# A change to a kernel

A Trainium2 kernel in raw Bass. Each change is traced through the code before it is run; then its result is given, and at the end why.

## The inputs

From the reference program:

~~~python
kernel_name = 'mk_lm_tower_d1_tok_ids768_r4_c4c8c2'
~~~

The reference program's inputs, by name, type and shape:

~~~text
x: int32 [4, 512]
L0_tok_weight: float32 [50257, 192]
L0_attn_qkv_weight: float32 [576, 192]
L0_attn_qkv_bias: float32 [576]
L0_attn_proj_weight: float32 [192, 192]
L0_attn_proj_bias: float32 [192]
L0_ffn_in_weight: float32 [768, 192]
L0_ffn_in_bias: float32 [768]
L0_ffn_out_weight: float32 [768, 192]
~~~

## The kernel

This version passes the check below. Parts that the changes do not touch are left out, as marked.

~~~python
from contextlib import ExitStack
import concourse.bass as bass
from concourse import mybir
F32 = mybir.dt.float32
F32R = mybir.dt.float32r
BF16 = mybir.dt.bfloat16
I32 = mybir.dt.int32
U32 = mybir.dt.uint32
ALU = mybir.AluOpType
ACT = mybir.ActivationFunctionType
AX = mybir.AxisListType
P = 128
HEADS = 12
# ... lines 14 to 17 left out
HPU = 4
TILE_COLS = 32
PARTS = 3
PRODUCTS = 7
# ... lines 22 to 26 left out
def decoder_layer(nc, x, emb, qkv_w, qkv_b, proj_w, proj_b, ffn_w1, ffn_b1, ffn_w2, out):
    BATCH, SEQ = x.shape
    C = emb.shape[1]
    F = ffn_w1.shape[0]
    HD = C // HEADS
    SCALE = float(HD) ** -0.5
    CH = C // 2
    CB = C - P
    WIDE = P + 2 * CB
    TT = SEQ // P
    NT = BATCH * TT
    GROUPS = HEADS // HPU
    STACK = PRODUCTS * HD
    ROWS = STACK + PARTS
    KT = TT
    FT = F // P
    UNIT_CH = HPU * HD
    UNITS = BATCH * GROUPS
    BLOCKS = (((0, 0), (0, 1)), ((1, 0), (1, 1)), ((0, 2), (1, 2)))
    QKT = len(BLOCKS)
    qk_parts = nc.dram_tensor("qk_parts", [BATCH, QKT, PARTS, P, SEQ], BF16, kind="Internal").ap()
    out_t = out.rearrange("b (p t) c -> b p t c", p=P)
    with ExitStack() as ctx:
        def sb(name, shape, dt=F32):
            return ctx.enter_context(nc.sbuf_tensor(name, shape, dt))
        def sem(name):
            return ctx.enter_context(nc.semaphore(name))
        ps = ctx.enter_context(nc.psum_tensor("ps", [P, 8, 512], F32))
        ids = sb("ids", [P, NT], I32)
        h = sb("h", [P, NT, C])
        z = sb("z", [P, 2, TT, WIDE])
        stats = sb("stats", [P, NT, 6])
        mv = sb("mv", [P, NT, 2])
        rstd = sb("rstd", [P, NT])
# ... lines 61 to 66 stand in the diff
        def borrow(kt, at, *shape):
            room = prob[:, kt:kt + 2, :, :].rearrange("p k h n -> p (k h n)")
            return room[:, at:at + shape[0] * shape[1]].rearrange("p (a b) -> p a b", a=shape[0])
        wq_nat = borrow(0, 0, QKT, WIDE)
        w1_nat = borrow(0, QKT * WIDE, FT, WIDE)
        wv_nat = borrow(0, (QKT + FT) * WIDE, 2, WIDE)[0:CH]
        wp_nat = borrow(0, (QKT + FT + 2) * WIDE, 2, WIDE)[0:CH]
        qk32, rest = borrow(2, 0, QKT, SEQ), borrow(2, QKT * SEQ, QKT, SEQ)
        qkvT = [sb(f"qkvT_{n}", [P, 2, 3 * C], F32R) for n in ("hi", "lo")]
        projT = [sb(f"projT_{n}", [P, 2, C], F32R) for n in ("hi", "lo")]
        w1T = [sb(f"w1T_{n}", [P, 2, F], F32R) for n in ("hi", "lo")]
        w2 = sb("w2", [P, FT, C])
        w2s = [sb(f"w2_{n}", [P, FT, C], F32R) for n in ("hi", "lo")]
        vbias = sb("vbias", [P, C])
        pbias = sb("pbias", [P, C])
        X = [[sb(f"X{i}_{n}", [P, SEQ], F32R) for n in ("hi", "lo", "both")] for i in range(2)]
        b1 = sb("b1", [P, FT])
        qkb = sb("qkb", [P, QKT])
        qkb_s = sb("qkb_s", [P, QKT])
        qk_scale = sb("qk_scale", [P, QKT])
        xT = sb("xT", [P, 2, BATCH * SEQ])
# ... lines 88 to 98 left out
        cs = sb("cs", [P, 2])
        inv = sb("inv", [P, 2])
        parts = sb("parts", [P, 2, QKT, PARTS, SEQ], BF16)
        room = parts[:, :, :, :, :].rearrange("p a b c n -> p (a b c n)").bitcast(F32)
        a_cur = room[:, 0:TT * WIDE].rearrange("p (t c) -> p t c", t=TT)
        hid32 = room[:, TT * WIDE:TT * WIDE + 2 * SEQ].rearrange("p (m n) -> p m n", m=2)
        v_all = sb("v_all", [P, BATCH, KT, C])
# ... lines 106 to 111 stand in the diff
        mrows = sb("mrows", [PARTS * HPU, SEQ], BF16)
        o_sb = z[:, 1, 0:2, :].rearrange("p t c -> p (t c)")
        rden = sb("rden", [P, TT, HPU])
        hid = [sb(f"hid_{n}", [P, FT, SEQ], F32R) for n in ("hi", "lo")]
        newton = sb("newton", [P, 3, NT])
        ids_in = sem("ids_in")
        gathered = [sem(f"gathered{b}") for b in range(BATCH)]
        wq_in, wp_in, w1_in, small_in, w2_in = (sem(n) for n in ("wq_in", "wp_in", "w1_in", "small_in", "w2_in"))
        consts = sem("consts")
        stats_done, aggr_done, rstd_steps, z_done = (sem(n) for n in ("stats_done", "aggr_done", "rstd_steps", "z_done"))
        root_done, wv_in = sem("root_done"), sem("wv_in")
# ... lines 123 to 128 stand in the diff
        qkb_ready = sem("qkb_ready")
        x_hi_done, x_lo_done, qk_mm, qk_taken, v_mm, v_taken = (sem(n) for n in ("x_hi_done", "x_lo_done", "qk_mm", "qk_taken", "v_mm", "v_taken"))
        hi_done, rest_done, mid_done, lo_done = (sem(n) for n in ("hi_done", "rest_done", "mid_done", "lo_done"))
        stored = [[sem(f"stored{i}_{j}") for j in range(QKT)] for i in range(2)]
        qk_in = [sem(f"qk_in{g}") for g in range(GROUPS)]
        m_in = [sem(f"m_in{g}") for g in range(GROUPS)]
        vu_ready = sem("vu_ready")
        a_mm, a_read = sem("a_mm"), sem("a_read")
        m_parts, m_turned, m_taken = (sem(n) for n in ("m_parts", "m_turned", "m_taken"))
        b_mm, p_ready = sem("b_mm"), sem("p_ready")
        pv_done = sem("pv_done")
        o_taken, o_turned, rden_ready, attn_ready = (sem(n) for n in ("o_taken", "o_turned", "rden_ready", "attn_ready"))
        a_copied, a_turned, aT_hi, aT_lo, proj_mm, h1_ready = (sem(n) for n in ("a_copied", "a_turned", "aT_hi", "aT_lo", "proj_mm", "h1_ready"))
        stats2, aggr2, eps2, rstd2, z2_done, z_turned, zT_hi, zT_lo = (sem(n) for n in ("stats2", "aggr2", "eps2", "rstd2", "z2_done", "z_turned", "zT_hi", "zT_lo"))
        f1_mm, gelu_done, hid_hi, hid_lo, f2_mm, y_ready, y_out = (sem(n) for n in ("f1_mm", "gelu_done", "hid_hi", "hid_lo", "f2_mm", "y_ready", "y_out"))
        def nat(tile, rows, j, c):
            return tile[0:rows, j, c * P:(c + 1) * P]
        weight_jobs = [(wq_in, 96, [(nat(wq_nat, P, j, c), j * P) for j in range(QKT)], qkvT, c, 0) for c in range(2)]
        weight_jobs += [(wv_in, 16, [(nat(wv_nat, CH, j, c), c * C + j * CH) for c in range(2) for j in range(2)],
                         qkvT, None, 2 * C)]
        weight_jobs += [(wp_in, 16, [(nat(wp_nat, CH, j, c), c * C + j * CH) for c in range(2) for j in range(2)],
                         projT, None, 0)]
        weight_jobs += [(w1_in, 16, [(nat(w1_nat, P, 3 * k + j, c), j * P) for j in range(3)], w1T, c, 3 * k * P)
                        for c in range(2) for k in range(2)]
        JOB_COLS = 3 * P
        def job_views(n):
            _, _, _, dst, c, col = weight_jobs[n]
            bank = ps[:, 4 + n % 4, 0:JOB_COLS]
            if c is None:
# ... lines 158 to 163 stand in the diff
        M_DMAS = 16 * PARTS
        EARLY = ((0,) * (QKT + TT), (0,) * (QKT + TT), (0, 0, 0, 0, 0, 1, 1), (3, 3, 3, 2, 2, 2, 2))
        def wait_apart(engine, semaphore, value):
            engine.wait_ge(semaphore, value)
            engine.sem_inc(passed, 1)
        passed = sem("passed")
        block = ctx.enter_context(nc.Block())
        @block.sync
        def _(sp):
            sp.dma_start(ids[:, :].rearrange("p (b t) -> p b t", t=TT), x.rearrange("b (p t) -> p b t", t=TT)).then_inc(ids_in, 16)
            for tile, halves in enumerate(BLOCKS):
                for half, (side, g) in enumerate(halves):
                    row = side * C + g * UNIT_CH
                    sp.dma_start(wq_nat[half * UNIT_CH:(half + 1) * UNIT_CH, tile, 0:C],
                                 qkv_w[row:row + UNIT_CH, :].rearrange("(h d) c -> d h c", d=HD)).then_inc(wq_in, 16)
            sp.dma_start(wv_nat[:, :, 0:C], qkv_w[2 * C:3 * C, :].rearrange("(j p) c -> p j c", p=CH)).then_inc(wv_in, 16)
            sp.dma_start(wp_nat[:, :, 0:C], proj_w.rearrange("(j p) c -> p j c", p=CH)).then_inc(wp_in, 16)
            sp.dma_start(w1_nat[:, :, 0:C], ffn_w1.rearrange("(j p) c -> p j c", p=P)).then_inc(w1_in, 16)
            for tile, halves in enumerate(BLOCKS):
                for half, (side, g) in enumerate(halves):
                    row = side * C + g * UNIT_CH
                    sp.dma_start(qkb[half * UNIT_CH:(half + 1) * UNIT_CH, tile:tile + 1],
                                 qkv_b[row:row + UNIT_CH].rearrange("(h d o) -> d h o", d=HD, o=1),
                                 allow_slow_non_contiguous=True).then_inc(small_in, 16)
            sp.dma_start(vbias[:, :], qkv_b[2 * C:3 * C].rearrange("(a c) -> a c", a=1).broadcast_to([P, C])).then_inc(small_in, 16)
# ... lines 189 to 194 stand in the diff
                    sp.dma_start(qk_parts[b, tile].rearrange("n r s -> r n s"), parts[:, b % 2, tile, :, :]).then_inc(stored[b % 2][tile], 16)
            def load_unit(b, g):
                for to, side, (n, count, first, step) in [(QS[g], 0, run) for run in Q_RUNS] + [(KS[g], 1, run) for run in K_RUNS]:
                    tile, half = next((i, j) for i in range(QKT) for j in range(2) if BLOCKS[i][j] == (side, g))
                    rows = slice(half * UNIT_CH, (half + 1) * UNIT_CH)
                    last = first + (count if step else 1)
                    piece = qk_parts[bass.ds(b, 1), tile, first:last, rows, :].rearrange(
# ... lines 202 to 208 stand in the diff
            store_parts(0, (2,))
            store_parts(1)
            load_unit(0, 1)
            store_parts(2)
            sp.wait_ge(stored[0][2], 16)
            load_unit(0, 2)
            store_parts(3)
            for tile in range(QKT):
                for buffer in stored:
                    sp.wait_ge(buffer[tile], 16 * BATCH // 2)
            with sp.Fori(1, BATCH) as b:
                for g in range(GROUPS):
                    sp.wait_ge(b_mm, PAIRS * KT * (GROUPS * (b - 1) + g + 1))
                    load_unit(b, g)
            with sp.Fori(0, BATCH) as b:
                sp.wait_ge(y_ready, 2 + 2 * b + 2)
                sp.dma_start(out_t[bass.ds(b, 1), :, :, :].rearrange("o p t c -> p (o t) c"),
                             h[:, bass.ds(TT * b, TT), :]).then_inc(y_out, 16)
            sp.wait_ge(y_out, 16 * BATCH)
        @block.gpsimd
        def _(gp):
            gp.wait_ge(ids_in, 16)
            def gather(b):
                for t in range(b * TT, (b + 1) * TT):
                    gp.indirect_dma_start(
# ... lines 234 to 237 left out
            gp.memset(ident[:, :], 0.0).then_inc(consts, 1)
            gp.memset(ident16[:, :], 0.0).then_inc(consts, 1)
            gp.wait_ge(consts, 2)
            for m in (ident, ident16):
                gp.affine_select(out=m[:, :], in_=m[:, :], compare_op=ALU.not_equal, fill=1.0,
                                 base=0, pattern=[[-1, P]], channel_multiplier=1).then_inc(consts, 1)
# ... lines 244 to 249 stand in the diff
            gp.wait_ge(xmax_ready, 1)
            gp.tensor_tensor(xpow[:, :], xmax[:, :], powers[:, 0, :], ALU.pow).then_inc(xpow_ready, 1)
            for n in range(QKT * BATCH):
                b, tile = n // QKT, n % QKT
                gp.wait_ge(mid_done, n + 1)
                gp.tensor_tensor(parts[:, b % 2, tile, 2, :], rest[:, tile, :], parts[:, b % 2, tile, 1, :], ALU.subtract).then_inc(lo_done, 1)
            def copy_v(b, g):
                chs = slice(g * UNIT_CH, (g + 1) * UNIT_CH)
                gp.tensor_tensor(
                    VU[g][:, :, :, 0:HD],
                    v_all[:, bass.ds(b, 1), :, chs].rearrange("p o t (h c) -> p (o t) h c", c=HD),
# ... lines 261 to 267 stand in the diff
            gp.tensor_tensor(h[:, :, :], h[:, :, :], pbias[:, :].unsqueeze(1).broadcast_to([P, NT, C]),
                             ALU.add).then_inc(bias_added, 1)
            gp.wait_ge(w2_in, 16)
            gp.tensor_copy(w2s[0][:, :, :], w2[:, :, :]).then_inc(w2_hi_done, 1)
            gp.wait_ge(w2_hi_done, 1)
            gp.tensor_tensor(w2s[1][:, :, :], w2[:, :, :], w2s[0][:, :, :].bitcast(F32), ALU.subtract).then_inc(w2_lo_done, 1)
            with gp.Fori(1, BATCH) as b:
                for g in range(GROUPS):
                    gp.wait_ge(pv_done, KT + KT * (GROUPS * (b - 1) + g + 1))
                    copy_v(b, g)
            def rstd_of(b):
                wait_apart(gp, aggr2, TT * b + TT)
                gp.tensor_scalar(rstd[:, 0:TT], mv[:, 0:TT, 1], EPS, None, ALU.add).then_inc(eps2, 1)
                gp.wait_ge(eps2, b + 1)
                gp.tensor_tensor(rstd[:, 0:TT], rstd[:, 0:TT], minus_half[:, 0:TT], ALU.pow).then_inc(rstd2, 1)
            def copy_attn(b):
                gp.wait_ge(attn_ready, 1 + GROUPS * (b + 1))
                if not (isinstance(b, int) and b == 0):
                    gp.wait_ge(a_turned, 2 * b)
                rows = attn[:, bass.ds(GROUPS * b, GROUPS), :, :].rearrange("p g t c -> p t g c")
                gp.tensor_copy(a_cur[:, :, 0:P].rearrange("p t (g c) -> p t g c", g=2),
# ... lines 289 to 323 stand in the diff
                for c, to in ((0, X[b % 2][0]), (1, X[b % 2][2])):
                    act.activation(to[:, :], xT[:, c, b * SEQ:(b + 1) * SEQ], ACT.Copy,
                                   scale=inv[:, c:c + 1]).then_inc(x_hi_done, 1)
            def max_rows(b, g, first=False):
                act.wait_ge(m_turned, GROUPS * b + g + 1)
                if not first:
                    before = (b, g - 1) if g else (b - 1, GROUPS - 1)
                    act.wait_ge(m_in[before[1]], M_DMAS * (before[0] + 1))
                act.activation(mrows[:, :], ps[0:PARTS * HPU, 7, :].bitcast(BF16)[:, 0:SEQ],
                               ACT.Copy).then_inc(m_taken, 1)
                act.wait_ge(m_taken, GROUPS * b + g + 1)
                for n in range(PARTS):
                    act.dma_start(QS[g][STACK + n:STACK + n + 1, :, :], mrows[n * HPU:(n + 1) * HPU, :]).then_inc(m_in[g], 16)
            def qkv_out(b, first=False):
                for tile in range(QKT):
                    act.wait_ge(qk_mm, QKT * b + tile + 1)
                    if not first:
                        act.wait_ge(lo_done, QKT * (b - 1) + tile + 1)
                    if b >= 2:
                        act.wait_ge(stored[b % 2][tile], 16 * (b // 2))
                    act.activation(qk32[:, tile, :], ps[:, 2 + tile, :], ACT.Identity, bias=qkb_s[:, tile:tile + 1],
                                   scale=qk_scale[:, tile:tile + 1]).then_inc(qk_taken, 1)
                    act.activation(parts[:, b % 2, tile, 0, :], ps[:, 2 + tile, :], ACT.Identity, bias=qkb_s[:, tile:tile + 1],
                                   scale=qk_scale[:, tile:tile + 1]).then_inc(hi_done, 1)
                for t in range(TT):
                    act.wait_ge(v_mm, TT * b + t + 1)
# ... lines 350 to 355 stand in the diff
                qkv_out(b, first=b == 0)
            max_rows(0, 0, first=True)
            def exps(step, kt):
                for pair in range(PAIRS):
                    act.wait_ge(b_mm, PAIRS * step + pair + 1)
                    if pair == 0:
                        act.wait_ge(pv_done, step + 1)
                    act.activation(prob[:, kt, 2 * pair:2 * pair + 2, :],
                                   ps[:, 2 + 2 * pair:4 + 2 * pair, :], ACT.Exp).then_inc(p_ready, 1)
            def out_copy(unit):
                act.wait_ge(pv_done, KT + KT * (unit + 1))
                act.wait_ge(o_turned, 1 + unit)
                act.activation(o_sb[:, :], ps[:, 6, :], ACT.Copy).then_inc(o_taken, 1)
            exps(0, 0)
            def unit_exps(b, g, last=False):
                unit = GROUPS * b + g
                exps(KT * unit + 1, 1)
                exps(KT * unit + 2, 2)
                if not last:
                    nb, ng = (b, g + 1) if g + 1 < GROUPS else (b + 1, 0)
                    max_rows(nb, ng)
                exps(KT * unit + 3, 3)
# ... lines 378 to 383 left out
            for g in range(GROUPS):
                unit_exps(BATCH - 1, g, last=g == GROUPS - 1)
            def high(b, buffer, bank, ready, done):
                for c, to in ((0, buffer[0]), (1, buffer[2])):
                    act.wait_ge(ready, 2 * b + c + 1)
                    act.activation(to[:, :], ps[:, bank + c, :], ACT.Copy).then_inc(done, 1)
            def gelus(b):
                for m in range(FT):
                    act.wait_ge(f1_mm, FT * b + m + 1)
                    act.wait_ge(hid_lo, FT * b + m + 1)
                    act.activation(hid32[:, m % 2, :], ps[:, 4 + m % 2, :], ACT.Gelu, bias=b1[:, m:m + 1]).then_inc(gelu_done, 1)
# ... lines 395 to 398 left out
            gelus(BATCH - 2)
            high(BATCH - 1, X[1], 0, z_turned, zT_hi)
            gelus(BATCH - 1)
        @block.vector
        def _(dve):
            dve.memset(eps[:, :], EPS).then_inc(filled, 1)
# ... lines 405 to 430 stand in the diff
                if n < 2:
                    dve.tensor_reduce(wmax_p[:, 0, n:n + 1], bank, AX.X, ALU.max,
                                      apply_absolute_value=True).then_inc(wmax_steps, 1)
                if n == 2:
                    dve.tensor_reduce(wmax_p[:, 1, :], bank, AX.X, ALU.max,
                                      apply_absolute_value=True).then_inc(wmax_steps, 1)
                dve.tensor_tensor(lo, bank, hi.bitcast(F32), ALU.subtract).then_inc(w_lo_done, 1)
            def largest(b):
# ... lines 439 to 446 stand in the diff
                for t in here:
                    dve.bn_stats(stats[:, t, :], h[:, t, :]).then_inc(stats_done, 1)
                dve.wait_ge(stats_done, (b + 1) * TT)
                for t in here:
                    dve.bn_aggr(mv[:, t, :], stats[:, t, :]).then_inc(aggr_done, 1)
                y, v = rstd[:, b * TT:(b + 1) * TT], newton[:, 0, b * TT:(b + 1) * TT]
                e = newton[:, 1, b * TT:(b + 1) * TT]
                dve.wait_ge(aggr_done, TT * (b + 1))
                dve.tensor_scalar(v, mv[:, b * TT:(b + 1) * TT, 1], EPS, None, ALU.add).then_inc(rstd_steps, 1)
                dve.wait_ge(root_done, b + 1)
                dve.reciprocal(y, root[:, b * TT:(b + 1) * TT]).then_inc(rstd_steps, 1)
                dve.wait_ge(rstd_steps, 5 * b + 2)
                dve.tensor_tensor(e, v, y, ALU.mult).then_inc(rstd_steps, 1)
                dve.wait_ge(rstd_steps, 5 * b + 3)
                dve.scalar_tensor_tensor(e, e, -0.5, y, ALU.mult, ALU.mult).then_inc(rstd_steps, 1)
                dve.wait_ge(rstd_steps, 5 * b + 4)
# ... lines 463 to 473 stand in the diff
                else:
                    largest(b - 1)
            largest(BATCH - 1)
            dve.wait_ge(xmax_steps, BATCH)
            dve.tensor_reduce(xmax[:, :], xmax_b[:, :, :], AX.X, ALU.max).then_inc(xmax_ready, 1)
            dve.wait_ge(wpow_ready, 1)
            dve.wait_ge(xpow_ready, 1)
            dve.tensor_tensor(raw[:, :], xpow[:, :], wpow[:, :], ALU.mult).then_inc(cs_steps, 1)
            dve.wait_ge(cs_steps, 1)
            dve.tensor_scalar(raw43[:, :], raw[:, :], FOUR_THIRDS_DOWN, None, ALU.mult).then_inc(cs_steps, 1)
            dve.wait_ge(cs_steps, 2)
            dve.tensor_scalar(cs[:, :].bitcast(U32), raw43[:, :].bitcast(U32), EXPONENT_BITS, None,
                              ALU.bitwise_and).then_inc(cs_steps, 1)
            dve.wait_ge(cs_steps, 3)
            dve.reciprocal(inv[:, :], cs[:, :]).then_inc(cs_steps, 2)
            dve.wait_ge(cs_steps, 5)
            def row_maximum(n, head, t):
                dve.wait_ge(a_mm, n + 1)
                dve.tensor_reduce(negmax[:, t, head:head + 1], ps[:, t % 2, :], AX.X, ALU.max,
                                  negate=True).then_inc(a_read, 1)
            def split_maximum(unit):
                dve.wait_ge(a_read, HPU * TT * (unit + 1))
# ... lines 496 to 499 left out
                dve.tensor_tensor(negrest[:, :, :], negmax[:, :, :], mparts[:, :, 0, :], ALU.subtract).then_inc(m_parts, 1)
# ... lines 501 to 503 left out
                dve.tensor_tensor(mparts[:, :, 2, :], negrest[:, :, :], mparts[:, :, 1, :], ALU.subtract).then_inc(m_parts, 1)
            def smooth_lo(b):
                hi, lo, both = X[b % 2]
                tokens = slice(b * SEQ, (b + 1) * SEQ)
                dve.wait_ge(x_hi_done, 2 * b + 1)
                dve.scalar_tensor_tensor(lo[:, :], xT[:, 0, tokens], inv[:, 0:1], hi[:, :].bitcast(F32),
                                         ALU.mult, ALU.subtract).then_inc(x_lo_done, 1)
# ... lines 511 to 522 stand in the diff
                dve.wait_ge(hi_done, n)
                dve.tensor_tensor(rest[:, tile, :], qk32[:, tile, :], parts[:, b % 2, tile, 0, :], ALU.subtract).then_inc(rest_done, 1)
                dve.wait_ge(rest_done, n)
                dve.tensor_copy(parts[:, b % 2, tile, 1, :], rest[:, tile, :]).then_inc(mid_done, 1)
            def chunk_maximum(chunk):
                for t in range(TT):
                    row_maximum(TT * chunk + t, chunk % HPU, t)
            def early_maxima(n, count):
                for i in range(n, n + count):
                    row_maximum(i, i // TT % HPU, i % TT)
                    if i == HPU * TT - 1:
                        split_maximum(0)
                return n + count
            early = 0
            for b in range(BATCH):
                if b + 1 < BATCH:
                    smooth_lo(b + 1)
                for tile in range(QKT):
                    split(b, tile)
                    early = early_maxima(early, EARLY[b][tile])
                early = early_maxima(early, sum(EARLY[b][QKT:]))
            early_maxima(early, LEAD * TT - early)
            def normalise(unit):
                o = ps[:, 7, :].rearrange("p (t h c) -> p t h c", t=TT, h=HPU)
                dve.wait_ge(o_turned, 1 + unit + 1)
                dve.reciprocal(rden[:, :, :], o[:, :, :, HD:HD + 1].rearrange("p t h o -> p t (h o)")).then_inc(rden_ready, 1)
                dve.wait_ge(rden_ready, unit + 1)
                dve.tensor_tensor(
                    attn[:, bass.ds(unit, 1), :, :].rearrange("p o t (h d) -> p (o t) h d", d=HD), o[:, :, :, 0:HD],
                    rden[:, :, :].unsqueeze(3).broadcast_to([P, TT, HPU, HD]), ALU.mult).then_inc(attn_ready, 1)
# ... lines 553 to 559 left out
            def high(b, buffer, bank, ready, done):
                for c, to in ((0, buffer[0]), (1, buffer[2])):
                    dve.wait_ge(ready, 2 * b + c + 1)
                    dve.tensor_copy(to[:, :], ps[:, bank + c, :]).then_inc(done, 1)
            def low(b, buffer, bank, hi_done, done):
                hi, lo, both = buffer
                dve.wait_ge(hi_done, 2 * b + 1)
                dve.tensor_tensor(lo[:, :], ps[:, bank, :], hi[:, :].bitcast(F32), ALU.subtract).then_inc(done, 1)
                dve.wait_ge(hi_done, 2 * b + 2)
                dve.tensor_tensor(both[CB:P, :], ps[CB:P, bank + 1, :], both[CB:P, :].bitcast(F32),
                                  ALU.subtract).then_inc(done, 1)
            def residual(b, bank):
                for i in range(2):
                    rows = h[:, bass.ds(TT * b + 2 * i, 2), :]
# ... lines 574 to 580 left out
                for t in range(TT):
                    dve.bn_aggr(mv[:, t, :], stats[:, t, :]).then_inc(aggr2, 1)
# ... lines 583 to 586 left out
            def split_hidden(b, tiles):
                for m in tiles:
# ... lines 589 to 591 left out
                    dve.tensor_tensor(hid[1][:, m, :], hid32[:, m % 2, :], hid[0][:, m, :].bitcast(F32),
                                      ALU.subtract).then_inc(hid_lo, 1)
            def result(b, i):
                rows = h[:, bass.ds(TT * b + 2 * i, 2), :]
# ... lines 596 to 628 left out
        @block.tensor
        def _(pe):
            mm = pe.matmul
            pe.nop().then_inc(pv_done, KT)
            pe.nop().then_inc(o_turned, 1)
            pe.nop().then_inc(attn_ready, 1)
# ... lines 635 to 658 stand in the diff
                for t in tiles:
                    if not (first and t < 2):
                        pe.wait_ge(a_read, TT * chunk + t - 1)
                    mm(ps[:, t % 2, :], QS[g][0:STACK, head, t * P:(t + 1) * P], KS[g][0:STACK, head, :],
                       start=True, stop=True).then_inc(a_mm, 1)
            def turn_max(unit):
                pe.wait_ge(m_parts, 4 * unit + 4)
                pe.wait_ge(attn_ready, 1 if isinstance(unit, int) and unit == 0 else unit)
                for t in range(TT):
                    last = pe.transpose(ps[0:PARTS * HPU, 7, :].bitcast(BF16)[:, t * P:(t + 1) * P],
                                        mparts[:, t, :, :].rearrange("p a h -> p (a h)"), ident16[:, :])
                last.then_inc(m_turned, 1)
            def scores(b, g, kt, step, pairs=range(PAIRS), first=False):
                if kt == 0 and 0 in pairs:
                    pe.wait_ge(m_in[g], M_DMAS * (b + 1))
                for pair in pairs:
                    if not first:
                        pe.wait_ge(p_ready, PAIRS * (step - 1) + pair + 1)
                    for head in (2 * pair, 2 * pair + 1):
                        last = mm(ps[:, 2 + head, :], KS[g][:, head, kt * P:(kt + 1) * P], QS[g][:, head, :],
                                  start=True, stop=True)
                    last.then_inc(b_mm, 1)
            def weigh(unit, g, kt, first=False):
                pe.wait_ge(p_ready, PAIRS * (KT * unit + kt + 1))
# ... lines 683 to 685 left out
                for head in range(HPU):
                    last = mm(ps[head * TILE_COLS:(head + 1) * TILE_COLS, 6, :], VU[g][:, kt, head, :],
                              prob[:, kt, head, :], start=kt == 0, stop=kt == KT - 1)
                last.then_inc(pv_done, 1)
            def turn_out(unit, final=False):
# ... lines 691 to 693 left out
                for t in range(TT):
                    last = pe.transpose(ps[:, 7, t * P:(t + 1) * P], o_sb[:, t * P:(t + 1) * P], ident[:, :])
                last.then_inc(o_turned, 1)
            def at(b, g, steps):
                return b + (g + steps) // GROUPS, (g + steps) % GROUPS
            def chunk(b, g, ahead, tiles=range(TT), first=False):
# ... lines 700 to 702 left out
                scores_for_max(nb, ng, ahead % HPU, HPU * (GROUPS * b + g) + ahead, tiles, first)
            def step(b, g, kt):
                unit = GROUPS * b + g
                nb, ng = at(b, g, (kt + 1) // KT)
                more = not (isinstance(nb, int) and nb == BATCH)
                for pair in range(PAIRS):
                    if more:
                        scores(nb, ng, (kt + 1) % KT, KT * unit + kt + 1, (pair,))
# ... lines 711 to 716 left out
            def turn(rows, bank, done):
                for c in range(2):
                    for t in range(TT):
                        last = pe.transpose(ps[:, bank + c, t * P:(t + 1) * P], rows[:, t, c * P:(c + 1) * P], ident[:, :])
                    last.then_inc(done, 1)
            def turn_attn(b, bank):
                pe.wait_ge(a_copied, 2 * b + 2)
                if bank:
# ... lines 725 to 731 stand in the diff
                for t in range(TT):
                    for i, (w, c, n) in enumerate(WX):
                        last = mm(ps[:, bank + t // 2, (t % 2) * 256:(t % 2) * 256 + C],
                                  X[0][n][:, t * P:(t + 1) * P], projT[w][:, c, :], start=i == 0, stop=i == 4)
                    if t % 2:
                        last.then_inc(proj_mm, 1)
            def ffn1(b):
                pe.wait_ge(zT_lo, 2 * b + 2)
                for m in range(FT):
                    if m >= 2:
                        pe.wait_ge(gelu_done, FT * b + m - 1)
                    for i, (w, c, n) in enumerate(WX):
                        last = mm(ps[:, 4 + m % 2, :], w1T[w][:, c, m * P:(m + 1) * P], X[1][n][:, :],
                                  start=i == 0, stop=i == 4)
                    last.then_inc(f1_mm, 1)
            def ffn2(b, half):
# ... lines 748 to 750 left out
                for t in (2 * half, 2 * half + 1):
                    for w, n in ((0, 0), (0, 1), (1, 0)):
                        for m in range(FT):
                            last = mm(ps[:, 6 + half, (t % 2) * 256:(t % 2) * 256 + C],
                                      hid[n][:, m, t * P:(t + 1) * P], w2s[w][:, m, :],
                                      start=m + n + w == 0, stop=m == FT - 1 and w == 1)
                last.then_inc(f2_mm, 1)
            def between(step):
                if step == LAST - 6:
                    pe.wait_ge(a_read, TT * HPU * UNITS)
# ... lines 761 to 770 left out
            def unit_steps(b, g):
                unit = GROUPS * b + g
                final = isinstance(b, int) and unit == UNITS - 1
                for kt in range(1, KT):
                    step(b, g, kt)
                    if isinstance(b, int):
                        between(KT * unit + kt)
                if not final:
                    nb, ng = at(b, g, 1)
                    step(nb, ng, 0)
                    if isinstance(b, int):
                        between(KT * unit + KT)
# ... lines 783 to 789 stand in the diff
                return n + count
            early, due = 0, 0
            for b in range(BATCH):
                for tile in range(QKT):
                    if b:
# ... lines 795 to 804 stand in the diff
                    early, due = early_banks(early, due), EARLY[b][tile]
                for t in range(TT):
                    n = TT * b + t
                    if n >= 3:
                        before = n - 3 if t >= 3 else TT * (b - 1) + (t if t else 3)
                        pe.wait_ge(v_taken, before + 1)
                    tok = slice(t * P, (t + 1) * P)
                    for i, (w, c, x_part) in enumerate(WX):
                        last = mm(ps[:, 5 + t % 3, 0:C], X[b % 2][x_part][:, tok], qkvT[w][:, c, 2 * C:3 * C],
                                  start=i == 0, stop=i == 4)
                    last.then_inc(v_mm, 1)
                    early, due = early_banks(early, due), EARLY[b][QKT + t]
            pe.wait_ge(v_taken, TT * (BATCH - 1) + 3)
            turn_max(0)
# ... lines 819 to 825 stand in the diff
                for g in range(GROUPS):
                    unit_steps(b, g)
            for g in range(GROUPS):
                unit_steps(BATCH - 1, g)
            pe.wait_ge(w2_lo_done, 1)
            with pe.Fori(0, BATCH - 2) as b:
# ... lines 832 to 846 left out
def kernel(**inputs):
# ... lines 848 to 857 left out
    shape = (*inputs['x'].shape, inputs['L0_tok_weight'].shape[1])
# ... lines 859 to 862 left out
~~~

## The check

Each version is built for the chip and then run in the instruction-level simulator with its race detector on. The run must end, and the outputs must be finite and agree with the reference within bounds. A version can fail by a data race, a semaphore race, a deadlock, NaN or inf, wrong values, a read of memory that it has not written, or a refusal by the build. The simulator fills memory that was never written with NaN and refuses most reads of bytes that still belong to an earlier tile.

## Change 1, to the kernel above

~~~diff
--- before.py
+++ after.py
@@ -61,6 +61,7 @@
         minus_half = sb("minus_half", [P, TT])
         eps = sb("eps", [P, 1])
         root = sb("root", [P, NT])
+        table = sb("table", [P, 1])
         ident = sb("ident", [P, P])
         ident16 = sb("ident16", [P, P], BF16)
         prob = sb("prob", [P, KT, HPU, SEQ])
@@ -106,6 +107,7 @@
         QS = [sb(f"QS{g}", [ROWS, HPU, SEQ], BF16) for g in range(GROUPS)]
         KS = [sb(f"KS{g}", [ROWS, HPU, SEQ], BF16) for g in range(GROUPS)]
         VU = [sb(f"VU{g}", [P, KT, HPU, TILE_COLS]) for g in range(GROUPS)]
+        ones = sb("ones", [PARTS, SEQ], BF16)
         negmax = sb("negmax", [P, TT, HPU])
         negrest = sb("negrest", [P, TT, HPU])
         mparts = sb("mparts", [P, TT, PARTS, HPU], BF16)
@@ -123,6 +125,8 @@
         w_hi_done, w_lo_done, bias_added = sem("w_hi_done"), sem("w_lo_done"), sem("bias_added")
         wmax_steps, w2_hi_done, w2_lo_done, doubled = (sem(n) for n in ("wmax_steps", "w2_hi_done", "w2_lo_done", "doubled"))
         turned, untied = sem("turned"), sem("untied")
+        w_turned, w_raw_done, w_lo_pool, z_twice, z2_twice = (sem(n) for n in ("w_turned", "w_raw_done", "w_lo_pool", "z_twice", "z2_twice"))
+        ones_in, far_scaled = sem("ones_in"), sem("far_scaled")
         xmax_steps, xmax_ready, wmax_ready = (sem(n) for n in ("xmax_steps", "xmax_ready", "wmax_ready"))
         xpow_ready, wpow_ready, cs_steps, w_scaled = (sem(n) for n in ("xpow_ready", "wpow_ready", "cs_steps", "w_scaled"))
         filled = sem("filled")
@@ -158,6 +162,14 @@
                 return (bank.rearrange("p (c n) -> p c n", c=2), *(d[:, :, col:col + C] for d in dst))
             return (bank, *(d[:, c, col:col + JOB_COLS] for d in dst))
         WJ = len(weight_jobs)
+        WEIGHTS_AFTER = ((), (4, 5), (6, 7), ())
+        QKV_JOBS = 3
+        def raw_weights(n):
+            room = v_all[:, :, :, :].rearrange("p b t c -> p (b t c)")
+            end = BATCH * KT * C - (WJ - 1 - n) * JOB_COLS
+            tile = room[:, end - JOB_COLS:end]
+            return tile.rearrange("p (c n) -> p c n", c=2) if weight_jobs[n][4] is None else tile
+        FILLED = 5 + 2 * QKT + 2 * GROUPS
         LAST = KT * UNITS - 1
         PAIRS = HPU // 2
         Q_DMAS = 16 * (len(Q_RUNS) + len(K_RUNS))
@@ -189,6 +201,9 @@
             sp.dma_start(pbias[:, :], proj_b.rearrange("(a c) -> a c", a=1).broadcast_to([P, C])).then_inc(small_in, 16)
             sp.dma_start(b1[:, :], ffn_b1.rearrange("(j p) -> p j", p=P), allow_slow_non_contiguous=True).then_inc(small_in, 16)
             sp.dma_start(w2[:, :, :], ffn_w2.rearrange("(j p) c -> p j c", p=P)).then_inc(w2_in, 16)
+            sp.wait_ge(filled, 5)
+            for g in range(GROUPS):
+                sp.dma_start(KS[g][STACK:ROWS, :, :], ones[:, :].unsqueeze(1).broadcast_to([PARTS, HPU, SEQ])).then_inc(ones_in, 16)
             def store_parts(b, tiles=range(QKT)):
                 for tile in tiles:
                     sp.wait_ge(lo_done, QKT * b + tile + 1)
@@ -202,7 +217,6 @@
                         "o n (d h) s -> (o n) d (h s)", d=HD).broadcast_to([count, HD, HPU * SEQ])
                     sp.dma_start(to[n * HD:(n + count) * HD, :, :].rearrange("r h s -> r (h s)"), piece).then_inc(qk_in[g], 16)
             store_parts(0, (0, 1))
-            sp.wait_ge(filled, 11)
             sp.wait_ge(stored[0][0], 16)
             sp.wait_ge(stored[0][1], 16)
             load_unit(0, 0)
@@ -244,6 +258,11 @@
             gather(1)
             gather(2)
             gather(3)
+            for n in range(QKV_JOBS, WJ):
+                _, hi, lo = job_views(n)
+                gp.wait_ge(w_raw_done, n + 1 - QKV_JOBS)
+                gp.wait_ge(w_hi_done, n + 1)
+                gp.tensor_tensor(lo, raw_weights(n), hi.bitcast(F32), ALU.subtract).then_inc(w_lo_pool, 1)
             gp.wait_ge(wmax_ready, 1)
             gp.wait_ge(filled, 4)
             gp.tensor_tensor(wpow[:, :], wmax[:, :], powers[:, 1, :], ALU.pow).then_inc(wpow_ready, 1)
@@ -261,7 +280,7 @@
                     vbias[:, chs].rearrange("p (h c) -> p h c", c=HD).unsqueeze(1).broadcast_to([P, KT, HPU, HD]),
                     ALU.add).then_inc(vu_ready, 1)
             gp.wait_ge(v_taken, TT * BATCH)
-            gp.wait_ge(filled, 17)
+            gp.wait_ge(filled, FILLED)
             for g in range(GROUPS):
                 copy_v(0, g)
             gp.wait_ge(z_done, 2 * NT)
@@ -289,35 +308,52 @@
                                rows[:, :, 0:2, :]).then_inc(a_copied, 1)
                 gp.tensor_copy(a_cur[:, :, P:WIDE].rearrange("p t (g c) -> p t g c", g=2),
                                rows[:, :, 2:3, :].broadcast_to([P, TT, 2, CB])).then_inc(a_copied, 1)
+            def twice(b):
+                gp.wait_ge(z2_done, TT * (b + 1))
+                gp.tensor_copy(z[:, 0, :, C:WIDE], z[:, 0, :, P:C]).then_inc(z2_twice, 1)
             copy_attn(0)
             rstd_of(0)
+            twice(0)
             copy_attn(1)
-            gp.wait_ge(z2_done, 2 * TT)
             rstd_of(1)
+            twice(1)
             with gp.Fori(2, BATCH) as b:
                 copy_attn(b)
-                gp.wait_ge(z2_done, 2 * TT * b)
                 rstd_of(b)
+                twice(b)
         @block.scalar
         def _(act):
             def roots(b):
                 here = slice(b * TT, (b + 1) * TT)
                 act.wait_ge(aggr_done, TT * (b + 1))
                 act.activation(root[:, here], mv[:, here, 1], ACT.Sqrt, bias=eps[:, 0:1]).then_inc(root_done, 1)
+            def high_weights(jobs):
+                for n in jobs:
+                    bank, hi, _ = job_views(n)
+                    act.wait_ge(w_turned, n + 1)
+                    if n >= QKV_JOBS:
+                        act.activation(raw_weights(n), bank, ACT.Copy).then_inc(w_raw_done, 1)
+                    act.activation(hi, bank, ACT.Copy).then_inc(w_hi_done, 1)
+            def twice(b):
+                act.wait_ge(z_done, TT * (b + 1))
+                act.activation(z[:, b % 2, :, C:WIDE], z[:, b % 2, :, P:C], ACT.Copy).then_inc(z_twice, 1)
             act.wait_ge(filled, 1)
-            for n in range(WJ):
-                bank, hi, _ = job_views(n)
-                act.wait_ge(turned, n + 1)
-                act.activation(hi, bank, ACT.Copy).then_inc(w_hi_done, 1)
+            act.activation(table[:, :], eps[:, :], ACT.Sqrt)
+            for tile, loaded, count in ((wq_nat, wq_in, 96), (wv_nat, wv_in, 16), (wp_nat, wp_in, 16), (w1_nat, w1_in, 16)):
+                act.wait_ge(loaded, count)
+                act.activation(tile[:, :, C:WIDE], tile[:, :, P:C], ACT.Copy).then_inc(doubled, 1)
+            high_weights(range(4))
             roots(0)
             for b in range(BATCH):
+                twice(b)
                 if b + 1 < BATCH:
                     roots(b + 1)
                 for k in (2 * b, 2 * b + 1):
-                    act.wait_ge(turned, WJ + k + 1)
+                    act.wait_ge(turned, k + 1)
                     act.activation(xT[:, k % 2, b * SEQ:(b + 1) * SEQ], ps[:, k % 4, :], ACT.Copy).then_inc(untied, 1)
+                high_weights(WEIGHTS_AFTER[b])
             act.wait_ge(qkb_ready, 1)
-            act.wait_ge(filled, 17)
+            act.wait_ge(filled, 5 + 2 * QKT)
             def smooth_hi(b):
                 if b >= 2:
                     act.wait_ge(v_mm, TT * (b - 1))
@@ -350,6 +386,8 @@
                     act.activation(v_all[:, b, t, :], ps[:, 5 + t % 3, 0:C], ACT.Copy).then_inc(v_taken, 1)
             act.wait_ge(cs_steps, 5)
             smooth_hi(0)
+            for part in qkvT:
+                act.activation(part[:, 1, :], part[:, 1, :].bitcast(F32), ACT.Copy, scale=cs[:, 1:2]).then_inc(far_scaled, 1)
             for b in range(BATCH):
                 if b + 1 < BATCH:
                     smooth_hi(b + 1)
@@ -405,26 +443,18 @@
             dve.memset(minus_half[:, :], -0.5).then_inc(filled, 1)
             dve.memset(powers[:, 0, :], ALPHA).then_inc(filled, 1)
             dve.memset(powers[:, 1, :], ALPHA - 1.0).then_inc(filled, 1)
-            for g in range(GROUPS):
-                dve.memset(KS[g][3 * 32:ROWS, :, :], 1.0).then_inc(filled, 1)
-                dve.memset(VU[g][:, :, :, HD:TILE_COLS], 0.0).then_inc(filled, 1)
-            dve.wait_ge(filled, 10)
-            for g in range(GROUPS):
-                dve.memset(VU[g][:, :, :, HD:HD + 1], 1.0)
-            dve.memset(newton[:, 2, :], 0.0).then_inc(filled, 1)
+            dve.memset(ones[:, :], 1.0).then_inc(filled, 1)
             for tile, halves in enumerate(BLOCKS):
                 for half, (side, _) in enumerate(halves):
                     dve.memset(qk_scale[half * UNIT_CH:(half + 1) * UNIT_CH, tile:tile + 1],
                                1.0 if side else SCALE).then_inc(filled, 1)
-            for tile, loaded, count in ((wq_nat, wq_in, 96), (wv_nat, wv_in, 16), (wp_nat, wp_in, 16), (w1_nat, w1_in, 16)):
-                dve.wait_ge(loaded, count)
-                dve.tensor_copy(tile[:, :, C:WIDE], tile[:, :, P:C]).then_inc(doubled, 1)
+            for g in range(GROUPS):
+                dve.memset(VU[g][:, :, :, HD:TILE_COLS], 0.0).then_inc(filled, 1)
+            dve.wait_ge(filled, FILLED - GROUPS)
+            for g in range(GROUPS):
+                dve.memset(VU[g][:, :, :, HD:HD + 1], 1.0).then_inc(filled, 1)
             def normal(to, rows, t, done):
-                dve.tensor_scalar(to[:, 0:P], rows[:, 0:P], mv[:, t, 0:1], rstd[:, t:t + 1],
-                                  ALU.subtract, ALU.mult).then_inc(done, 1)
-                dve.tensor_scalar(to[:, P:WIDE].rearrange("p (a c) -> p a c", a=2),
-                                  rows[:, P:C].unsqueeze(1).broadcast_to([P, 2, CB]), mv[:, t, 0:1], rstd[:, t:t + 1],
-                                  ALU.subtract, ALU.mult).then_inc(done, 1)
+                dve.tensor_scalar(to[:, 0:C], rows, mv[:, t, 0:1], rstd[:, t:t + 1], ALU.subtract, ALU.mult).then_inc(done, 1)
             def low_weights(n):
                 bank, hi, lo = job_views(n)
                 dve.wait_ge(w_hi_done, n + 1)
@@ -439,8 +469,6 @@
                 dve.wait_ge(untied, 2 * (b + 1))
                 dve.tensor_reduce(xmax_b[:, :, b], xT[:, :, b * SEQ:(b + 1) * SEQ], AX.X, ALU.max,
                                   apply_absolute_value=True).then_inc(xmax_steps, 1)
-            for n in range(WJ):
-                low_weights(n)
             for b in range(BATCH):
                 here = range(b * TT, (b + 1) * TT)
                 dve.wait_ge(gathered[b], 16 * TT)
@@ -463,11 +491,13 @@
                 dve.scalar_tensor_tensor(y, e, 1.5, y, ALU.add, ALU.mult).then_inc(rstd_steps, 1)
                 dve.wait_ge(rstd_steps, 5 * b + 5)
                 if b >= 2:
-                    dve.wait_ge(turned, WJ + 2 * (b - 1))
+                    dve.wait_ge(turned, 2 * (b - 1))
                 for t in here:
                     normal(z[:, b % 2, t % TT, :], h[:, t, :], t, z_done)
                 if b == 0:
-                    dve.wait_ge(wmax_steps, 3)
+                    for n in range(QKV_JOBS):
+                        low_weights(n)
+                    dve.wait_ge(wmax_steps, QKV_JOBS)
                     dve.tensor_tensor(wmax[:, :], wmax_p[:, 0, :], wmax_p[:, 1, :], ALU.max).then_inc(wmax_ready, 1)
                     dve.wait_ge(small_in, 16 * 9)
                     dve.tensor_tensor(qkb_s[:, :], qkb[:, :], qk_scale[:, :], ALU.mult).then_inc(qkb_ready, 1)
@@ -511,12 +541,9 @@
                 dve.wait_ge(x_hi_done, 2 * b + 2)
                 dve.scalar_tensor_tensor(both[CB:P, :], xT[CB:P, 1, tokens], inv[CB:P, 1:2],
                                          both[CB:P, :].bitcast(F32), ALU.mult, ALU.subtract).then_inc(x_lo_done, 1)
-            for c in range(2):
-                for part in qkvT:
-                    dve.tensor_scalar(part[:, c, :], part[:, c, :].bitcast(F32), cs[:, c:c + 1], None,
-                                      ALU.mult).then_inc(w_scaled, 1)
-                if c == 0:
-                    smooth_lo(0)
+            for part in qkvT:
+                dve.tensor_scalar(part[:, 0, :], part[:, 0, :].bitcast(F32), cs[:, 0:1], None, ALU.mult).then_inc(w_scaled, 1)
+            smooth_lo(0)
             def split(b, tile):
                 n = QKT * b + tile + 1
                 dve.wait_ge(qk_taken, n)
@@ -635,24 +662,32 @@
             pe.nop().then_inc(y_ready, 2)
             pe.nop().then_inc(hid_lo, 2)
             pe.wait_ge(consts, 4)
-            for n, (_, _, tiles, _, _, _) in enumerate(weight_jobs):
-                pe.wait_ge(doubled, (1, 1, 2, 3, 4, 4, 4, 4)[n])
-                if n >= 4:
-                    pe.wait_ge(w_lo_done, n - 3)
-                for src, col in tiles:
-                    rows = src.shape[0]
-                    last = pe.transpose(ps[:, 4 + n % 4, col:col + rows], src, ident[0:rows, 0:rows])
-                last.then_inc(turned, 1)
+            def turn_weights(jobs):
+                for n in jobs:
+                    pe.wait_ge(doubled, (1, 1, 2, 3, 4, 4, 4, 4)[n])
+                    if 4 <= n < 4 + QKV_JOBS:
+                        pe.wait_ge(w_lo_done, n - 3)
+                    if n >= 4 + QKV_JOBS:
+                        pe.wait_ge(w_hi_done, n - 3)
+                    for src, col in weight_jobs[n][2]:
+                        rows = src.shape[0]
+                        last = pe.transpose(ps[:, 4 + n % 4, col:col + rows], src, ident[0:rows, 0:rows])
+                    last.then_inc(w_turned, 1)
+            turn_weights(range(4))
             for b in range(BATCH):
-                pe.wait_ge(z_done, 2 * TT * (b + 1))
                 for c in range(2):
                     k = 2 * b + c
+                    if c == 0:
+                        pe.wait_ge(z_done, TT * (b + 1))
+                    else:
+                        pe.wait_ge(z_twice, b + 1)
                     if k >= 4:
                         pe.wait_ge(untied, k - 3)
                     for t in range(TT):
                         last = pe.transpose(ps[:, k % 4, t * P:(t + 1) * P],
                                             z[:, b % 2, t, c * P:(c + 1) * P], ident[:, :])
                     last.then_inc(turned, 1)
+                turn_weights(WEIGHTS_AFTER[b])
             def scores_for_max(b, g, head, chunk, tiles, first=False):
                 if head == 0 and 0 in tiles:
                     pe.wait_ge(qk_in[g], Q_DMAS * (b + 1))
@@ -725,7 +760,7 @@
                     pe.wait_ge(h1_ready, 2 * b)
                 turn(a_cur, bank, a_turned)
             def turn_z(b):
-                pe.wait_ge(z2_done, 2 * TT * (b + 1))
+                pe.wait_ge(z2_twice, b + 1)
                 turn(z[:, 0, :, :], 0, z_turned)
             def project(b, bank):
                 pe.wait_ge(aT_lo, 2 * b + 2)
@@ -783,7 +818,8 @@
                 turn_out(unit, final)
             WX = ((0, 0, 0), (0, 0, 1), (1, 0, 0), (0, 1, 2), (1, 1, 2))
             pe.wait_ge(untied, 2 * BATCH)
-            pe.wait_ge(w_lo_done, WJ)
+            pe.wait_ge(w_lo_done, QKV_JOBS)
+            pe.wait_ge(w_lo_pool, WJ - QKV_JOBS)
             def early_banks(n, count):
                 for i in range(n, n + count):
                     chunk(0, 0, i // TT, (i % TT,), first=i < TT)
@@ -795,10 +831,16 @@
                         pe.wait_ge(hi_done, QKT * (b - 1) + tile + 1)
                     cols = slice(tile * P, (tile + 1) * P)
                     for i, (w, c, n) in enumerate(WX):
-                        if tile == 0 and i in (0, 1, 3):
-                            if b == 0:
-                                pe.wait_ge(w_scaled, (1, 2, None, 4)[i])
-                            pe.wait_ge(x_hi_done, 2 * b + 1) if i == 0 else pe.wait_ge(x_lo_done, 2 * b + (i + 1) // 2)
+                        if b + tile == 0 and i == 0:
+                            pe.wait_ge(w_scaled, 2)
+                        if b + tile == 0 and i >= 3:
+                            pe.wait_ge(far_scaled, w + 1)
+                        if tile == 0 and i == 0:
+                            pe.wait_ge(x_hi_done, 2 * b + 1)
+                        if tile == 0 and i == 1:
+                            pe.wait_ge(x_lo_done, 2 * b + 1)
+                        if tile == 0 and i == 3:
+                            pe.wait_ge(x_lo_done, 2 * b + 2)
                         last = mm(ps[:, 2 + tile, :], qkvT[w][:, c, cols], X[b % 2][n][:, :],
                                   start=i == 0, stop=i == 4)
                     last.then_inc(qk_mm, 1)
@@ -819,7 +861,7 @@
             early_banks(early, LEAD * TT - early)
             pe.wait_ge(hi_done, QKT * BATCH)
             pe.wait_ge(v_taken, TT * BATCH)
-            pe.wait_ge(filled, 11)
+            pe.wait_ge(ones_in, 16 * GROUPS)
             scores(0, 0, 0, 0, first=True)
             step(0, 0, 0)
             with pe.Fori(0, BATCH - 1) as b:
~~~

### Trace

1. The diff in order.
- New SBUF `table` [P,1]. New SBUF `ones` [PARTS, SEQ] BF16.
- New semaphores `w_turned, w_raw_done, w_lo_pool, z_twice, z2_twice, ones_in, far_scaled`.
- `WEIGHTS_AFTER`, `QKV_JOBS = 3`, `raw_weights(n)` in `v_all`, `FILLED`.
- sync: three DMAs put `ones` into `KS[g][STACK:ROWS]`; the `filled` 11 wait is removed.
- gpsimd: low parts of jobs 3 to 7; wait on `FILLED`; `twice(b)` for the second normalisation; `z2_done` waits removed.
- scalar: Sqrt warm-up into `table`, weight doubling, `high_weights`, `twice(b)` on `z`, scaling of `qkvT` chunk 1.
- vector: memsets reordered, `newton[:, 2, :]` memset removed, doubling removed, `normal` made one instruction, `low_weights` only for jobs 0 to 2, `turned` recounted, chunk 0 scaling only.
- tensor: `turn_weights`, `z_done` recounted to `TT * (b + 1)`, `z_twice`, `z2_twice`, `w_lo_pool`, `far_scaled`, `ones_in`.

2. Sizes. `HD = C // HEADS` with `HEADS = 12` gives HD = C/12. The tiles fit C = 192: CH = 96, CB = 64, WIDE = 256, HD = 16, STACK = 112, ROWS = 115. `bn_aggr` and `v_all` use TT = KT = 4, BATCH = 4 (four gathers), NT = 16, GROUPS = 3, QKT = 3.

3. `filled`. Increments in vector order: `eps` 1, `minus_half` 2, `powers` 3 and 4, `ones` 5, six `qk_scale` to 11, three VU zeros to 14, three VU ones to 17. FILLED = 5 + 6 + 6 = 17. `dve.wait_ge(filled, FILLED - GROUPS)` is 14, so the column HD is set to 1.0 after the zeros. sync waits for 5, which covers `ones`; scalar waits for 11, which covers `qk_scale`. Only vector increments it. The counts close.

4. Does any row of KS lose its writer? The old memset covered rows 96 to 114; now rows 112 to 114 come from the DMA (count 16 each, 48 in all) and rows 0 to 111 from `load_unit`, disjoint. `pe.wait_ge(ones_in, 16 * GROUPS)` precedes `scores(0, 0, 0, 0, first=True)`, and the maxima read only `[0:STACK]`. A DMA semaphore's full increment means its data has landed, as the Trainium skill states in "DMA: Bandwidth & Descriptors"; 48 requires all three. Closed.

5. Weight doubling on scalar. Each copy waits for its own load, writes columns 192 to 255 from 128 to 191, and increments `doubled`. `turn_weights` waits (1, 1, 2, 3, 4, 4, 4, 4), which matches. `high_weights(range(4))` comes after all four doublings and PE needs at most 3 for those jobs. No cycle.

6. Weight banks 4 to 7. Jobs 4, 5, 6 reuse banks 4, 5, 6 after `w_lo_done` 1, 2, 3, which vector gives at b == 0. Job 7 reuses bank 7 after `w_hi_done` 4; scalar's raw copy of job 3 comes before that high copy in its strict FIFO. Closed.

7. `raw_weights`. `v_all` holds 4·4·192 = 3072 floats. Job 7 ends at 3072, job 3 begins at 3072 − 5·384 = 1152. gpsimd waits for `w_raw_done` n − 2 and `w_hi_done` n + 1. Later `v_all` writes follow `v_mm`, which PE issues after `w_lo_pool` 5. gpsimd waits here for jobs 4 to 7, which scalar does after the b = 1 and b = 2 untie steps; those need vector's normalisation and gathers, all issued earlier on gpsimd. No cycle.

8. First normalisation. `normal(z[:, b % 2, t % TT, :], h[:, t, :], t, z_done)` now increments once: 4 per b, so 4, 8, 12, 16. PE c = 0 waits `TT * (b + 1)`: 4 to 16. scalar's `twice(b)` waits the same, and PE c = 1 waits `z_twice` b + 1. For b = 2, vector waits `turned` 2, which follows `z_twice` 1 and both transposes of b = 0. Reuse of `z` closes.

9. Are all readers of `z_done` recounted? gpsimd, after `copy_v(0, g)`, keeps as an unchanged context line `gp.wait_ge(z_done, 2 * NT)`. That asks for 2·16 = 32. In the old code `normal` incremented twice per token tile, so the total was 2·16 = 32, exactly the constant. Now the total from the printed calls is 16.

10. Could another increment make up the 16? `z_done` is passed as `done` only in the vector loop over b printed here; scalar's `twice` increments `z_twice`. PE's initial nops, printed in full across the code and the diff, do not name it. Some vector lines of the second half are left out, but they are unchanged, and the old total of 32 was supplied entirely by the doubled `normal`. An extra increment there would also have to come before `bias_added`, though those lines handle the later, `z2_done` normalisation. Nothing printed raises it beyond 16.

11. What hangs? gpsimd stops before `h[:, :, :] + pbias`, so `bias_added`, `w2_hi_done` and `w2_lo_done` never rise. It also never reaches the `Fori(1, BATCH)` that copies V for later batches, nor `copy_attn`. PE has `pe.wait_ge(w2_lo_done, 1)` before its final loop and cannot pass it. The block cannot end; sync also waits on `y_ready` for ever. Vector and scalar stall on PE's products in turn.

12. Does a fault come sooner? Chunk 1 scaling on scalar writes `qkvT[:, 1, :]` after `cs_steps` 5, which follows vector's low weights; PE waits `w_scaled` 2 and `far_scaled` w + 1 at the chunk 1 products (i = 3, w = 0; i = 4, w = 1). The V products come after. `inv` and `cs` are covered by the same wait. The warm-up reads `eps` after `filled` 1. Scalar Copy from PSUM into F32R and with a per-partition scale is already the form used for weights and X. Nothing earlier is found.

13. Second normalisation. `twice(b)` on gpsimd waits `z2_done` 4(b + 1), moves SBUF to SBUF, and PE waits `z2_twice` b + 1. Vector's guard on reusing `z[:, 0]` is left out, so it is not judged. `newton[:, 2, :]` has no printed reader.

14. Finding: the new counts are consistent except one. `gp.wait_ge(z_done, 2 * NT)` needs 32 and gets at most 16, on every schedule. The forecast is a hang: gpsimd waits for ever and PE behind it.

Verdict before the run: it deadlocks (chance of passing: 3 in 100).

### Result

The version deadlocked.

~~~text
DeadlockException: Deadlock detected!
simulate(): machine quiescent with 9 timeline(s) still parked — deadlock:
  The program has branches, so an instruction said to be still to come may never run.
  Core 0: PL is stuck at I-355 (TensorTensor, kernel.py:287): z_done (Sem114) is 16 and must be >= 32. Everything found on this core that adds to it has run; DVE I-1198 (TensorScalarPtr, kernel.py:457) is the last in program order.
  Core 0: SP is stuck at I-3410 (FusedRegOps, just before kernel.py:218): b_mm (Sem170) is 28 and must be >= 32. PE I-2178 (Matmult, kernel.py:713) adds 1 on each pass of its loop, and PE is stuck in that loop at I-2691; 43 more instructions would add to it.
  Core 0: PE is stuck at I-2691 (EventSemaphore, just before kernel.py:722): vu_ready (Sem164) is 3 and must be >= 4. PL I-376 (TensorTensor, kernel.py:277) would add 1, but comes 7 instructions after I-355, where PL is stuck; 2 more instructions would add to it.
  Core 0: DVE is stuck at I-1446 (TensorReduce, kernel.py:522): a_mm (Sem165) is 79 and must be >= 80. PE I-2191 (Matmult, kernel.py:697) adds 1 on each pass of its loop, and PE is stuck in that loop at I-2691; 63 more instructions would add to it.
  Core 0: ACT is stuck at I-684 (RegisterAlu, just before kernel.py:401): b_mm (Sem170) is 28 and must be >= 29. PE I-2178 (Matm
~~~

## Trying a fix

Steps 9 to 11 found this fault. PL is stuck at I-355 because `z_done` is 16 and must be >= 32, exactly `2 * NT` against one increment per tile. The repair asks for `NT`; the other printed `z_done` waits are already recounted.

~~~diff
--- before.py
+++ after.py
@@ -284,5 +284,5 @@
             for g in range(GROUPS):
                 copy_v(0, g)
-            gp.wait_ge(z_done, 2 * NT)
+            gp.wait_ge(z_done, NT)
             gp.tensor_tensor(h[:, :, :], h[:, :, :], pbias[:, :].unsqueeze(1).broadcast_to([P, NT, C]),
                              ALU.add).then_inc(bias_added, 1)
~~~

All 16 first-normalisation instructions increment `z_done` once, so the wait passes only after every read of `h` by them, and the in-place bias addition stays ordered. PL then reaches `bias_added`, the V copies and the `w2` split. The new risk is the second half, now run for the first time: the left-out guards on `z[:, 0]` and `rstd` may carry another old count or a missing order. The printed counts there agree, so passing is likely. Chance of passing: 85 in 100.

The patched version passed the check.

The run confirms that `gp.wait_ge(z_done, NT)` removes the hang and that the check meets no second fault behind it; the patched version was not run on a chip. The patch cures the fault: 16 still requires every `normal` of the first normalisation, so the addition into `h` keeps its order. It gives up neither an overlap nor any part of the change. The left-out guards that the forecast feared caused no failure.

## Why change 1 failed

A wait cannot pass when all the increments of its semaphore together fall short of it. The rule comes from the code and the message. Before the change, two increments per token tile made up the full count, and the wait held gpsimd's in-place addition to `h` behind every `normal` of the first normalisation.

A chip would hang too (not run); the Trainium skill, in "Debugging Trainium Hangs", lists unsatisfiable semaphore waits as a cause.

The trace in hindsight. Step 9 decided it. Step 10 rested partly on left-out vector lines; the message settles that doubt, as everything found that adds to `z_done` had run, and the patched version passed with the smaller count.

Step 11 is false on where SP stops, and for PE it names a wait that PE does not reach. "sync also waits on `y_ready` for ever": SP is parked earlier, on `b_mm`, 28 against 32. PE could indeed not pass `pe.wait_ge(w2_lo_done, 1)`, but it is parked before that, in its unit loop, on `vu_ready`, 3 against 4. The step had already noted the missing V copies, which are the true link.

The vector and scalar part of step 11 agrees with the message: `a_mm` is 79 against 80 and `b_mm` 28 against 29.

To carry over. When a change alters how many increments a semaphore gets, as by merging instructions that each incremented it, recount every wait on that semaphore on every engine, including unchanged context lines, against the new counts.
